# Flat high/rest split of the down-projection for the later duos, with adapter copies, stores and the tail of the pipeline rescheduled

A Trainium2 kernel in raw Bass, reviewed for correctness before it was run.

## The reference

~~~python
import numpy as np
import jax
import jax.numpy as jnp
def _softmax(x, axis=-1):
    return jax.nn.softmax(x, axis=axis)
def _gelu(x):
    return jax.nn.gelu(x, approximate=True)
def _silu(x):
    return jax.nn.silu(x)
def _sigmoid(x):
    return jax.nn.sigmoid(x)
def _layernorm(x, axis=-1, eps=1e-05):
    m = jnp.mean(x, axis=axis, keepdims=True)
    v = jnp.var(x, axis=axis, keepdims=True)
    return (x - m) / jnp.sqrt(v + eps)
def _scatter_add(tgt, idx, src, axis=0):
    return tgt.at[idx].add(src)
def _segment_sum(src, seg, n):
    return jax.ops.segment_sum(src, seg, n)
kernel_name = 'mk_cond_resid_d1_seqx_r4_3d6235'
def setup_inputs(seed: int=0):
    np.random.seed(seed)
    _w = jnp.asarray
    def _rec_inputs():
        import jax
        import jax.numpy as jnp
        _rk = jax.random.key(seed)
        x = -0.000125 + 0.9999 * jax.random.normal(jax.random.fold_in(_rk, 1), (64, 64, 1024), jnp.float32)
        _lenS = 64 - jax.random.randint(jax.random.fold_in(_rk, 7), (64,), 0, max(1, 64 // 4) + 1, jnp.int32)
        _lenS2 = 64 - jax.random.randint(jax.random.fold_in(_rk, 8), (64,), 0, max(1, 64 // 4) + 1, jnp.int32)
        itok_B_3_7 = jax.random.randint(jax.random.fold_in(_rk, 11), (64,), 3, 8, jnp.int32)
        return (x, itok_B_3_7)
    x, itok_B_3_7 = _rec_inputs()
    def _L0_cond_setup():
        import jax, jax.numpy as jnp
        import numpy as np
        RANK = 16
        ALPHA = 16.0
        SCALING = ALPHA / RANK
        N_ADAPTERS = 8
        IN_F = 1024
        OUT_F = 1024
        BATCH = 4
        SEQ = 512
        key = jax.random.key(seed)
        kx, ka, kb, ki = jax.random.split(key, 4)
        x = jax.random.normal(kx, (BATCH, SEQ, IN_F), dtype=jnp.float32)
        A = jax.random.normal(ka, (N_ADAPTERS, OUT_F, RANK), dtype=jnp.float32) * 0.02
        B = jax.random.normal(kb, (N_ADAPTERS, RANK, IN_F), dtype=jnp.float32) * 0.02
        adapter_ids = jax.random.randint(ki, (BATCH,), 0, N_ADAPTERS, dtype=jnp.int32)
        return {'x': x, 'A': A, 'B': B, 'adapter_ids': adapter_ids}
    _L0_cond_all = _L0_cond_setup()
    _L0_cond_in = {k: v for k, v in _L0_cond_all.items() if k in ('A', 'B')}
    del _L0_cond_all
    return {'x': x, 'itok_B_3_7': itok_B_3_7, 'L0_cond_A': _L0_cond_in['A'], 'L0_cond_B': _L0_cond_in['B']}
def reference(x, itok_B_3_7, L0_cond_A, L0_cond_B):
    import jax
    import jax.numpy as jnp
    def _L0_cond_ref(x, A, B, adapter_ids):
        import jax, jax.numpy as jnp
        import numpy as np
        RANK = 16
        ALPHA = 16.0
        SCALING = ALPHA / RANK
        N_ADAPTERS = 8
        IN_F = 1024
        OUT_F = 1024
        BATCH = 4
        SEQ = 512
        B_sel = B[adapter_ids]
        A_sel = A[adapter_ids]
        Bx = jnp.einsum('bni,bri->bnr', x, B_sel)
        out = jnp.einsum('bnr,bor->bno', Bx, A_sel)
        return out * SCALING
    x = x + _L0_cond_ref(x, L0_cond_A, L0_cond_B, itok_B_3_7)
    return x
_drawn_inputs = setup_inputs
def setup_inputs(seed=0):
    import zlib
    import numpy as np
    out = dict(_drawn_inputs(seed))
    spreads = {}
    factors = {}
    for name, (base, spread) in spreads.items():
        noise = np.random.default_rng([zlib.crc32(name.encode()), seed]).standard_normal(out[name].shape)
        drawn = base * np.exp(spread * noise) if base else spread * noise
        out[name] = jnp.asarray(drawn.astype(out[name].dtype))
    for name, factor in factors.items():
        out[name] = (out[name] * factor).astype(out[name].dtype)
    return out
~~~

## The kernel before

This version passed the check below.

~~~python
from contextlib import ExitStack
import numpy as np
import concourse.bass as bass
from concourse import mybir
def lora_kernel(nc: bass.Bass, x: bass.AP, ids: bass.AP, a_in: bass.AP, b_in: bass.AP, out: bass.AP):
    F32, F32R, I32 = mybir.dt.float32, mybir.dt.float32r, mybir.dt.int32
    ALU = mybir.AluOpType
    SEQS, SEQ, D = x.shape
    ADAPTERS, RANK, _ = b_in.shape
    P = 128
    CHUNKS = D // P
    PER_TILE = P // SEQ
    DUO_SEQS = 2 * PER_TILE
    DUOS = SEQS // DUO_SEQS
    TILES = 2 * DUOS
    BANK = 512
    HALF = CHUNKS // 2
    HALVES = D // BANK
    J = BANK // P
    QUAD = 2 * RANK
    K_UP = 4 * RANK
    UNITS = 4
    B_UNITS = 2
    A_BANKS = 5
    A_BANK_OF = (0, 1, 2, 3, 4, 0, 1, 2)
    A_BY_ACT = (1, 3, 5)
    A_BY_DVE = (0, 2, 4, 6, 7)
    B_HOME, A_HOME, PARTS_HOME, TURNED_HOME = TILES - 1, TILES - 2, TILES - 4, TILES - 6
    B_OWN = CHUNKS * RANK
    WARM_UPS = 21
    SQUARE = 2 * RANK
    PAIRS = ADAPTERS // 2
    PER_ROW = BANK // SQUARE
    SPLITS = 2
    PER_SPLIT = PAIRS // SPLITS
    rows = x.rearrange("s t d -> (s t) d").rearrange("(n p) d -> p n d", p=P)
    out_rows = out.rearrange("s t d -> (s t) d").rearrange("(n p) d -> p n d", p=P)
    LOADS = [(t, t + 1) for t in range(4)] + [(t, t + 2) for t in range(4, 10, 2)]
    LOADS += [(t, t + 4) for t in range(10, 30, 4)] + [(30, 32)]
    STORES_BY_ACT = {5: (0, 4), 7: (4, 8), 9: (8, 12)}
    STORES = [(12, 16)] + [(t, t + 2) for t in range(16, 24, 2)] + [(t, t + 1) for t in range(24, TILES)]
    LOAD_OF = {tile: n for n, (first, end) in enumerate(LOADS) for tile in range(first, end)}
    ctx = ExitStack()
    with ctx:
        def sb(name, shape, dt=F32):
            return ctx.enter_context(nc.sbuf_tensor(name, shape, dt))
        def pb(name, shape):
            return ctx.enter_context(nc.psum_tensor(name, shape, F32))
        def sem(name):
            return ctx.enter_context(nc.semaphore(name))
        x_all = sb("x_all", [P, TILES, D])
        id_row = sb("id_row", [1, SEQS], I32)
        b_table = sb("b_table", [P, ADAPTERS * B_OWN])
        a_table = sb("a_table", [P, ADAPTERS * BANK], F32R)
        ident = sb("ident", [P, P])
        twice = sb("twice", [P, P], F32R)
        x_t = [sb(f"x_t{i}", [P, CHUNKS, 2, P]) for i in range(2)]
        b_duo = [sb(f"b_duo{i}", [P, DUO_SEQS, CHUNKS, QUAD]) for i in range(2)]
        bx_parts = [sb(f"bx_parts{i}", [P, DUO_SEQS, P], F32R) for i in range(2)]
        a_duo = [sb(f"a_duo{i}", [P, DUO_SEQS, BANK], F32R) for i in range(2)]
        b_nat = x_all[:, B_HOME, :]
        a_nat = x_all[:, A_HOME, :]
        a_parts = x_all[:, PARTS_HOME:A_HOME, :].rearrange("p n d -> p (n d)")
        a_turned = x_all[:, TURNED_HOME:PARTS_HOME, :].rearrange("p n d -> p (n d)")
        a_rounded = a_duo[1]
        t_bank = [pb(f"t_bank{i}", [P, BANK]) for i in range(2)]
        bx_bank = [pb(f"bx_bank{i}", [P, BANK]) for i in range(2)]
        y_banks = [pb(f"y_banks{i}", [P, D]) for i in range(2)]
        ids_loaded = sem("ids_loaded")
        a_loaded = sem("a_loaded")
        b_loaded = sem("b_loaded")
        x_loaded = [sem(f"x_loaded{n}") for n in range(len(LOADS))]
        stored = sem("stored")
        ident_steps = sem("ident_steps")
        parts_zeroed = sem("parts_zeroed")
        twice_zeroed = sem("twice_zeroed")
        twice_filled = sem("twice_filled")
        a_high_done = sem("a_high_done")
        a_rest_done = sem("a_rest_done")
        a_turned_done = sem("a_turned_done")
        a_rounded_done = sem("a_rounded_done")
        t_filled = sem("t_filled")
        t_copied = sem("t_copied")
        a_filled = sem("a_filled")
        a_copied_act = sem("a_copied_act")
        a_copied_dve = sem("a_copied_dve")
        a_gathered = sem("a_gathered")
        b_gathered = sem("b_gathered")
        bx_done = sem("bx_done")
        high_done = sem("high_done")
        rest_done = sem("rest_done")
        parts_done = sem("parts_done")
        y_filled = sem("y_filled")
        y_drained = sem("y_drained")
        block = ctx.enter_context(nc.Block())
        def a_bank(a):
            n = A_BANK_OF[a]
            if n == A_BANKS - 1:
                return bx_bank[1][:, :]
            return y_banks[n % 2][:, n // 2 * BANK:(n // 2 + 1) * BANK]
        def a_raw(split):
            size = PER_SPLIT * PER_ROW * RANK
            return a_nat[:, split * size:(split + 1) * size].rearrange("p (l r) -> p l r", r=RANK)
        def a_part(split, part):
            size = PER_SPLIT * BANK
            return (a_parts[:, split * size:(split + 1) * size]
                    .rearrange("p (l t r) -> p l t r", t=2, r=RANK)[:, :, part, :])
        def a_columns(a):
            return a_table[:, a * BANK:(a + 1) * BANK].rearrange("k (i m) -> k i m", i=SQUARE)
        def a_filled_columns(a):
            return a_bank(a).rearrange("k (m i) -> k i m", i=SQUARE)
        def own_tokens(duo, first_row, end_row):
            blocks = (bx_parts[duo % 2][first_row:end_row, :, :]
                      .rearrange("k (t s) (b n) -> k t (s b) n", t=2, b=PER_TILE))
            return blocks[:, :, 0::PER_TILE + 1, :]
        @block.sync
        def _(sp):
            sp.dma_start(a_nat.rearrange("p (j w) -> p j w", j=PAIRS),
                         a_in.rearrange("a (b m) r -> (a b) (m r)", m=PER_ROW).rearrange("(j p) w -> p j w", j=PAIRS)
                         ).then_inc(a_loaded, 16)
            for n, (first, end) in enumerate(LOADS):
                if end > TURNED_HOME:
                    sp.wait_ge(t_filled, B_UNITS)
                    sp.wait_ge(a_rounded_done, PAIRS)
                sp.dma_start(x_all[:, first:end, :], rows[:, first:end, :]).then_inc(x_loaded[n], 16)
            for first, end in STORES:
                sp.wait_ge(y_drained, end)
                sp.dma_start(out_rows[:, first:end, :], x_all[:, first:end, :]).then_inc(stored, 16)
            sp.wait_ge(stored, 16 * (len(STORES) + len(STORES_BY_ACT)))
        @block.gpsimd
        def _(pool):
            nc.gpsimd.memset(ident[:, :], 0.0).then_inc(ident_steps, 1)
            pool.wait_ge(ident_steps, 1)
            nc.gpsimd.affine_select(out=ident[:, :], in_=ident[:, :], compare_op=ALU.not_equal, fill=1.0,
                                    base=0, pattern=[[-1, P]], channel_multiplier=1).then_inc(ident_steps, 1)
            for i in range(2):
                nc.gpsimd.memset(bx_parts[i][:, :, :].bitcast(F32), 0.0).then_inc(parts_zeroed, 1)
            nc.gpsimd.memset(twice[:, :].bitcast(F32), 0.0).then_inc(twice_zeroed, 1)
            pool.wait_ge(ids_loaded, 16)
            def adapters_of(duo):
                return nc.values_load_multi_w_load_instructions(
                    id_row[0:1, duo * DUO_SEQS:(duo + 1) * DUO_SEQS], engines=[pool.engine],
                    min_val=0, max_val=ADAPTERS - 1,
                    skip_runtime_bounds_check_because="the ids are indices of the adapters")[1]
            def round_a(j):
                pool.wait_ge(a_turned_done, j + 1)
                nc.gpsimd.tensor_copy(a_rounded[:, j, :], a_turned[:, j * BANK:(j + 1) * BANK]
                                      ).then_inc(a_rounded_done, 1)
            def gather_b(duo, adapters):
                if duo >= 2:
                    pool.wait_ge(bx_done, duo - 1)
                for k in range(DUO_SEQS):
                    last = nc.gpsimd.tensor_copy(b_duo[duo % 2][:, k, :, :].rearrange("p c (e r) -> p c e r", e=2),
                                                 b_table[:, bass.ds(adapters[k] * B_OWN, B_OWN)]
                                                 .rearrange("p (c r) -> p c r", c=CHUNKS).unsqueeze(2)
                                                 .to_broadcast([P, CHUNKS, 2, RANK]))
                last.then_inc(b_gathered, 1)
            def gather_a(duo, adapters):
                if duo >= 2:
                    pool.wait_ge(y_filled, 2 * (duo - 1))
                for k in range(DUO_SEQS):
                    last = nc.gpsimd.tensor_copy(a_duo[duo % 2][:, k, :],
                                                 a_table[:, bass.ds(adapters[k] * BANK, BANK)])
                last.then_inc(a_gathered, 1)
            here = adapters_of(0)
            for j in range(PAIRS):
                round_a(j)
                if j == PAIRS // 2 - 1:
                    pool.wait_ge(t_copied, B_UNITS)
                    gather_b(0, here)
            for duo in range(DUOS):
                if duo + 1 < DUOS:
                    after = adapters_of(duo + 1)
                    gather_b(duo + 1, after)
                if duo == 0:
                    pool.wait_ge(a_copied_act, len(A_BY_ACT))
                    pool.wait_ge(a_copied_dve, len(A_BY_DVE))
                gather_a(duo, here)
                here = after
        @block.tensor
        def _(pe):
            pe.wait_ge(ident_steps, 2)
            for _ in range(WARM_UPS):
                nc.tensor.transpose(t_bank[0][:, 0:P], ident[:, :], ident[:, :])
            pe.wait_ge(b_loaded, 16)
            for unit in range(B_UNITS):
                for c in range(HALF):
                    last = nc.tensor.transpose(bx_bank[unit][:, c * P:(c + 1) * P],
                                               b_nat[:, (unit * HALF + c) * P:(unit * HALF + c + 1) * P], ident[:, :])
                last.then_inc(t_filled, 1)
            def a_pair(j):
                pe.wait_ge(a_rounded_done, j + 1)
                if j == 0:
                    pe.wait_ge(twice_filled, PAIRS)
                for e in range(2):
                    before = A_BANK_OF[2 * j + e] if 2 * j + e >= A_BANKS else None
                    if before in A_BY_ACT:
                        pe.wait_ge(a_copied_act, A_BY_ACT.index(before) + 1)
                    if before in A_BY_DVE:
                        pe.wait_ge(a_copied_dve, A_BY_DVE.index(before) + 1)
                    half = slice(e * K_UP, (e + 1) * K_UP)
                    last = nc.tensor.matmul(a_bank(2 * j + e), twice[half, :], a_rounded[half, j, :],
                                            start=True, stop=True)
                last.then_inc(a_filled, 1)
            def transpose_unit(duo, unit):
                tile, half = unit // 2, unit % 2
                load = LOAD_OF[2 * duo + tile]
                if unit == 0 or half == 0 and load > LOAD_OF[2 * duo]:
                    pe.wait_ge(x_loaded[load], 16)
                if duo or unit >= 2:
                    pe.wait_ge(t_copied, B_UNITS + UNITS * duo + unit - 1)
                for c in range(HALF):
                    at = (half * HALF + c) * P
                    last = nc.tensor.transpose(t_bank[unit % 2][:, c * P:(c + 1) * P],
                                               x_all[:, 2 * duo + tile, at:at + P], ident[:, :])
                last.then_inc(t_filled, 1)
            def down(duo, first, end):
                if first == 0:
                    pe.wait_ge(b_gathered, duo + 1)
                    if duo == 1:
                        pe.wait_ge(a_copied_dve, A_BY_DVE.index(A_BANKS - 1) + 1)
                pe.wait_ge(t_copied, B_UNITS + UNITS * duo + (3 if end <= HALF else 4))
                for c in range(first, end):
                    for k in range(DUO_SEQS):
                        tile, s = k // PER_TILE, k % PER_TILE
                        last = nc.tensor.matmul(bx_bank[duo % 2][k * QUAD:(k + 1) * QUAD, 0:SEQ],
                                                b_duo[duo % 2][:, k, c, :],
                                                x_t[duo % 2][:, c, tile, s * SEQ:(s + 1) * SEQ],
                                                start=(c == 0), stop=(c == CHUNKS - 1))
                if end == CHUNKS:
                    last.then_inc(bx_done, 1)
            def up(duo):
                pe.wait_ge(a_gathered, duo + 1)
                pe.wait_ge(parts_done, duo + 1)
                for tile in range(2):
                    if duo == 0:
                        pe.wait_ge(a_copied_act, len(A_BY_ACT))
                        pe.wait_ge(a_copied_dve, len(A_BY_DVE))
                    else:
                        pe.wait_ge(y_drained, 2 * (duo - 1) + tile + 1)
                    for s in range(PER_TILE):
                        for h in range(HALVES):
                            ranks = slice(h * K_UP, (h + 1) * K_UP)
                            k = tile * PER_TILE + s
                            last = nc.tensor.matmul(y_banks[tile][:, h * BANK:(h + 1) * BANK],
                                                    bx_parts[duo % 2][ranks, k, :], a_duo[duo % 2][ranks, k, :],
                                                    start=(s == 0), stop=(s == PER_TILE - 1))
                    last.then_inc(y_filled, 1)
            transpose_unit(0, 0)
            transpose_unit(0, 1)
            transpose_unit(0, 2)
            transpose_unit(0, 3)
            a_pair(0)
            a_pair(1)
            for duo in range(DUOS):
                if duo + 1 < DUOS:
                    transpose_unit(duo + 1, 0)
                    transpose_unit(duo + 1, 1)
                if duo == 0:
                    a_pair(2)
                down(duo, 0, HALF)
                if duo == 0:
                    a_pair(3)
                if duo + 1 < DUOS:
                    transpose_unit(duo + 1, 2)
                    transpose_unit(duo + 1, 3)
                down(duo, HALF, CHUNKS)
                if duo:
                    up(duo - 1)
            up(DUOS - 1)
        @block.scalar
        def _(act):
            act.dma_start(b_nat, b_in.rearrange("a r i -> (a r) i")).then_inc(b_loaded, 16)
            act.dma_start(id_row[:, :], ids.rearrange("(o s) -> o s", o=1)).then_inc(ids_loaded, 16)
            def double_parts(duo):
                act.wait_ge(rest_done, duo + 1)
                nc.scalar.copy(own_tokens(duo, K_UP, 2 * K_UP),
                               own_tokens(duo, 0, K_UP)).then_inc(parts_done, 1)
            act.wait_ge(a_loaded, 16)
            for split in range(SPLITS):
                nc.scalar.copy(a_part(split, 0).bitcast(F32R), a_raw(split)).then_inc(a_high_done, 1)
            for unit in range(B_UNITS):
                act.wait_ge(t_filled, unit + 1)
                nc.scalar.copy(
                    b_table[:, :].rearrange("p (a c r) -> p c a r", a=ADAPTERS, c=CHUNKS)
                    [:, unit * HALF:(unit + 1) * HALF],
                    bx_bank[unit][:, :].rearrange("p (c a r) -> p c a r", c=HALF, a=ADAPTERS)).then_inc(t_copied, 1)
            def copy_x(duo, unit):
                tile, half = unit // 2, unit % 2
                act.wait_ge(t_filled, B_UNITS + UNITS * duo + unit + 1)
                nc.scalar.copy(x_t[duo % 2][:, half * HALF:(half + 1) * HALF, tile, :],
                               t_bank[unit % 2][:, :].rearrange("p (c n) -> p c n", c=HALF)).then_inc(t_copied, 1)
            def copy_a(a):
                act.wait_ge(a_filled, a // 2 + 1)
                nc.scalar.copy(a_columns(a), a_filled_columns(a)).then_inc(a_copied_act, 1)
            def split_high(duo):
                act.wait_ge(bx_done, duo + 1)
                if duo < 2:
                    act.wait_ge(parts_zeroed, duo + 1)
                else:
                    act.wait_ge(y_filled, 2 * (duo - 1))
                for k in range(DUO_SEQS):
                    s = k % PER_TILE
                    last = nc.scalar.copy(bx_parts[duo % 2][0:QUAD, k, s * SEQ:(s + 1) * SEQ],
                                          bx_bank[duo % 2][k * QUAD:(k + 1) * QUAD, 0:SEQ])
                last.then_inc(high_done, 1)
            for unit in range(UNITS):
                copy_x(0, unit)
            copy_a(A_BY_ACT[0])
            for duo in range(DUOS):
                if duo in STORES_BY_ACT:
                    first, end = STORES_BY_ACT[duo]
                    act.wait_ge(y_drained, end)
                    act.dma_start(out_rows[:, first:end, :], x_all[:, first:end, :]).then_inc(stored, 16)
                if duo + 1 < DUOS:
                    copy_x(duo + 1, 0)
                    copy_x(duo + 1, 1)
                if duo == 0:
                    copy_a(A_BY_ACT[1])
                if duo:
                    double_parts(duo - 1)
                if duo + 1 < DUOS:
                    copy_x(duo + 1, 2)
                    copy_x(duo + 1, 3)
                if duo == 0:
                    copy_a(A_BY_ACT[2])
                split_high(duo)
            double_parts(DUOS - 1)
        @block.vector
        def _(dve):
            for half in range(HALVES):
                dve.wait_ge(twice_zeroed, 1)
                dve.wait_ge(ident_steps, 2)
                for e in range(2):
                    quad = slice((2 * e + half) * SQUARE, (2 * e + half + 1) * SQUARE)
                    nc.vector.tensor_copy(twice[quad, half * K_UP:(half + 1) * K_UP].rearrange("p (e k) -> p e k", e=2),
                                          ident[quad, quad].unsqueeze(1).to_broadcast([SQUARE, 2, SQUARE])
                                          ).then_inc(twice_filled, 1)
            for split in range(SPLITS):
                dve.wait_ge(a_high_done, split + 1)
                nc.vector.tensor_tensor(a_part(split, 1).bitcast(F32R), a_raw(split), a_part(split, 0),
                                        ALU.subtract).then_inc(a_rest_done, 1)
                dve.wait_ge(a_rest_done, split + 1)
                for j in range(split * PER_SPLIT, (split + 1) * PER_SPLIT):
                    columns = slice(j * BANK, (j + 1) * BANK)
                    nc.vector.transpose(a_turned[:, columns], a_parts[:, columns]).then_inc(a_turned_done, 1)
            for a in A_BY_DVE:
                dve.wait_ge(a_filled, a // 2 + 1)
                nc.vector.tensor_copy(a_columns(a), a_filled_columns(a)).then_inc(a_copied_dve, 1)
            def split_rest(duo):
                dve.wait_ge(high_done, duo + 1)
                for k in range(DUO_SEQS):
                    s = k % PER_TILE
                    cols = slice(s * SEQ, (s + 1) * SEQ)
                    last = nc.vector.tensor_tensor(bx_parts[duo % 2][QUAD:K_UP, k, cols],
                                                   bx_bank[duo % 2][k * QUAD:(k + 1) * QUAD, 0:SEQ],
                                                   bx_parts[duo % 2][0:QUAD, k, cols], ALU.subtract)
                last.then_inc(rest_done, 1)
            def add_x(duo, tile):
                dve.wait_ge(y_filled, 2 * duo + tile + 1)
                here = x_all[:, 2 * duo + tile, :]
                product = y_banks[tile][:, :]
                nc.vector.tensor_tensor(here, product, here, ALU.add).then_inc(y_drained, 1)
            split_rest(0)
            for duo in range(1, DUOS):
                add_x(duo - 1, 0)
                split_rest(duo)
                add_x(duo - 1, 1)
            add_x(DUOS - 1, 0)
            add_x(DUOS - 1, 1)
def kernel(x, itok_B_3_7, L0_cond_A, L0_cond_B):
    import concourse.bacc as bacc
    from concourse.bass_utils import run_bass_kernel_spmd
    nc = bacc.Bacc("TRN2", target_bir_lowering=False, num_devices=1)
    arrays, args = {}, []
    for name, a in (("x", x), ("ids", itok_B_3_7), ("A", L0_cond_A), ("B", L0_cond_B)):
        a = np.ascontiguousarray(a)
        arrays[f"in_{name}"] = a
        args.append(nc.dram_tensor(f"in_{name}", a.shape, mybir.dt.from_np(a.dtype), kind="ExternalInput").ap())
    out = nc.dram_tensor("out_y", x.shape, mybir.dt.float32, kind="ExternalOutput").ap()
    lora_kernel(nc, *args, out)
    return run_bass_kernel_spmd(nc, [arrays], core_ids=[0]).results[0]["out_y"]
~~~

## The change

For duos 4 to 15 the change rounds the whole down-projection bank in one ScalarE copy and forms the remainder in one VectorE subtraction, instead of four small subtractions per duo. ScalarE then places the remainder into `bx_parts`, so `parts_done` can be signalled within the same trip. One adapter copy moves from ScalarE to VectorE, and the first half of `down(0)` runs before the last adapter pairs. Stores are regrouped, the last two up-projections are written out, and VectorE's last subtractions and additions are reordered to shorten the tail.

~~~diff
--- before.py
+++ after.py
@@ -22,24 +22,25 @@
     UNITS = 4
     B_UNITS = 2
     A_BANKS = 5
     A_BANK_OF = (0, 1, 2, 3, 4, 0, 1, 2)
-    A_BY_ACT = (1, 3, 5)
-    A_BY_DVE = (0, 2, 4, 6, 7)
+    A_BY_ACT = (1, 3)
+    A_BY_DVE = (0, 2, 4, 5, 6, 7)
     B_HOME, A_HOME, PARTS_HOME, TURNED_HOME = TILES - 1, TILES - 2, TILES - 4, TILES - 6
     B_OWN = CHUNKS * RANK
     WARM_UPS = 21
+    FLAT = tuple(range(4, DUOS))
     SQUARE = 2 * RANK
     PAIRS = ADAPTERS // 2
     PER_ROW = BANK // SQUARE
     SPLITS = 2
     PER_SPLIT = PAIRS // SPLITS
     rows = x.rearrange("s t d -> (s t) d").rearrange("(n p) d -> p n d", p=P)
     out_rows = out.rearrange("s t d -> (s t) d").rearrange("(n p) d -> p n d", p=P)
     LOADS = [(t, t + 1) for t in range(4)] + [(t, t + 2) for t in range(4, 10, 2)]
-    LOADS += [(t, t + 4) for t in range(10, 30, 4)] + [(30, 32)]
-    STORES_BY_ACT = {5: (0, 4), 7: (4, 8), 9: (8, 12)}
-    STORES = [(12, 16)] + [(t, t + 2) for t in range(16, 24, 2)] + [(t, t + 1) for t in range(24, TILES)]
+    LOADS += [(t, t + 4) for t in range(10, 30, 4)] + [(30, TILES)]
+    STORES_BY_ACT = {4: (0, 4), 7: (4, 8), 10: (8, 12)}
+    STORES = [(12, 18), (18, 22), (22, 24), (24, 26)] + [(t, t + 1) for t in range(26, TILES)]
     LOAD_OF = {tile: n for n, (first, end) in enumerate(LOADS) for tile in range(first, end)}
     ctx = ExitStack()
     with ctx:
         def sb(name, shape, dt=F32):
@@ -52,8 +53,10 @@
         id_row = sb("id_row", [1, SEQS], I32)
         b_table = sb("b_table", [P, ADAPTERS * B_OWN])
         a_table = sb("a_table", [P, ADAPTERS * BANK], F32R)
         ident = sb("ident", [P, P])
+        high_flat = sb("high_flat", [P, 2, SEQ], F32R)
+        rest_flat = sb("rest_flat", [P, 2, SEQ], F32R)
         twice = sb("twice", [P, P], F32R)
         x_t = [sb(f"x_t{i}", [P, CHUNKS, 2, P]) for i in range(2)]
         b_duo = [sb(f"b_duo{i}", [P, DUO_SEQS, CHUNKS, QUAD]) for i in range(2)]
         bx_parts = [sb(f"bx_parts{i}", [P, DUO_SEQS, P], F32R) for i in range(2)]
@@ -88,8 +91,11 @@
         b_gathered = sem("b_gathered")
         bx_done = sem("bx_done")
         high_done = sem("high_done")
         rest_done = sem("rest_done")
+        flat_high_done = sem("flat_high_done")
+        flat_rest_done = sem("flat_rest_done")
+        rest_copied = sem("rest_copied")
         parts_done = sem("parts_done")
         y_filled = sem("y_filled")
         y_drained = sem("y_drained")
         block = ctx.enter_context(nc.Block())
@@ -255,26 +261,57 @@
             for duo in range(DUOS):
                 if duo + 1 < DUOS:
                     transpose_unit(duo + 1, 0)
                     transpose_unit(duo + 1, 1)
+                down(duo, 0, HALF)
                 if duo == 0:
                     a_pair(2)
-                down(duo, 0, HALF)
-                if duo == 0:
                     a_pair(3)
                 if duo + 1 < DUOS:
                     transpose_unit(duo + 1, 2)
                     transpose_unit(duo + 1, 3)
                 down(duo, HALF, CHUNKS)
-                if duo:
+                if 0 < duo < DUOS - 1:
                     up(duo - 1)
-            up(DUOS - 1)
+            def product(bank, duo, k, h, start, stop):
+                ranks = slice(h * K_UP, (h + 1) * K_UP)
+                return nc.tensor.matmul(bank, bx_parts[duo % 2][ranks, k, :], a_duo[duo % 2][ranks, k, :],
+                                        start=start, stop=stop)
+            def last_up(duo, tile, bank):
+                for s in range(PER_TILE):
+                    for h in range(HALVES):
+                        last = product(bank[:, h * BANK:(h + 1) * BANK], duo, tile * PER_TILE + s, h,
+                                       s == 0, s == PER_TILE - 1)
+                last.then_inc(y_filled, 1)
+            before, end = DUOS - 2, DUOS - 1
+            pe.wait_ge(a_gathered, before + 1)
+            pe.wait_ge(parts_done, before + 1)
+            pe.wait_ge(y_drained, 2 * before - 1)
+            last_up(before, 0, y_banks[0])
+            pe.wait_ge(y_drained, 2 * before)
+            last_up(before, 1, y_banks[1])
+            pe.wait_ge(a_gathered, end + 1)
+            pe.wait_ge(parts_done, end + 1)
+            pe.wait_ge(y_drained, 2 * before + 1)
+            last_up(end, 0, y_banks[0])
+            pe.wait_ge(y_drained, 2 * before + 2)
+            last_up(end, 1, y_banks[1])
         @block.scalar
         def _(act):
             act.dma_start(b_nat, b_in.rearrange("a r i -> (a r) i")).then_inc(b_loaded, 16)
             act.dma_start(id_row[:, :], ids.rearrange("(o s) -> o s", o=1)).then_inc(ids_loaded, 16)
+            def copy_rest(duo):
+                act.wait_ge(flat_rest_done, FLAT.index(duo) + 1)
+                for k in range(DUO_SEQS):
+                    s = k % PER_TILE
+                    last = nc.scalar.copy(bx_parts[duo % 2][QUAD:K_UP, k, s * SEQ:(s + 1) * SEQ],
+                                          rest_flat[k * QUAD:(k + 1) * QUAD, duo % 2, :])
+                last.then_inc(rest_copied, 1)
             def double_parts(duo):
-                act.wait_ge(rest_done, duo + 1)
+                if duo in FLAT:
+                    act.wait_ge(rest_copied, FLAT.index(duo) + 1)
+                else:
+                    act.wait_ge(rest_done, duo + 1 - sum(d < duo for d in FLAT))
                 nc.scalar.copy(own_tokens(duo, K_UP, 2 * K_UP),
                                own_tokens(duo, 0, K_UP)).then_inc(parts_done, 1)
             act.wait_ge(a_loaded, 16)
             for split in range(SPLITS):
@@ -294,8 +331,12 @@
                 act.wait_ge(a_filled, a // 2 + 1)
                 nc.scalar.copy(a_columns(a), a_filled_columns(a)).then_inc(a_copied_act, 1)
             def split_high(duo):
                 act.wait_ge(bx_done, duo + 1)
+                if duo in FLAT:
+                    if duo - 2 in FLAT:
+                        act.wait_ge(flat_rest_done, FLAT.index(duo - 2) + 1)
+                    nc.scalar.copy(high_flat[:, duo % 2, :], bx_bank[duo % 2][:, 0:SEQ]).then_inc(flat_high_done, 1)
                 if duo < 2:
                     act.wait_ge(parts_zeroed, duo + 1)
                 else:
                     act.wait_ge(y_filled, 2 * (duo - 1))
@@ -316,17 +357,17 @@
                     copy_x(duo + 1, 0)
                     copy_x(duo + 1, 1)
                 if duo == 0:
                     copy_a(A_BY_ACT[1])
-                if duo:
+                if duo and duo - 1 not in FLAT:
                     double_parts(duo - 1)
                 if duo + 1 < DUOS:
                     copy_x(duo + 1, 2)
                     copy_x(duo + 1, 3)
-                if duo == 0:
-                    copy_a(A_BY_ACT[2])
                 split_high(duo)
-            double_parts(DUOS - 1)
+                if duo in FLAT:
+                    copy_rest(duo)
+                    double_parts(duo)
         @block.vector
         def _(dve):
             for half in range(HALVES):
                 dve.wait_ge(twice_zeroed, 1)
@@ -347,8 +388,15 @@
             for a in A_BY_DVE:
                 dve.wait_ge(a_filled, a // 2 + 1)
                 nc.vector.tensor_copy(a_columns(a), a_filled_columns(a)).then_inc(a_copied_dve, 1)
             def split_rest(duo):
+                if duo in FLAT:
+                    dve.wait_ge(flat_high_done, FLAT.index(duo) + 1)
+                    if duo - 2 in FLAT:
+                        dve.wait_ge(rest_copied, FLAT.index(duo - 2) + 1)
+                    nc.vector.tensor_tensor(rest_flat[:, duo % 2, :], bx_bank[duo % 2][:, 0:SEQ],
+                                            high_flat[:, duo % 2, :], ALU.subtract).then_inc(flat_rest_done, 1)
+                    return
                 dve.wait_ge(high_done, duo + 1)
                 for k in range(DUO_SEQS):
                     s = k % PER_TILE
                     cols = slice(s * SEQ, (s + 1) * SEQ)
@@ -361,12 +409,18 @@
                 here = x_all[:, 2 * duo + tile, :]
                 product = y_banks[tile][:, :]
                 nc.vector.tensor_tensor(here, product, here, ALU.add).then_inc(y_drained, 1)
             split_rest(0)
-            for duo in range(1, DUOS):
+            for duo in range(1, DUOS - 2):
                 add_x(duo - 1, 0)
                 split_rest(duo)
                 add_x(duo - 1, 1)
+            split_rest(DUOS - 2)
+            add_x(DUOS - 3, 0)
+            add_x(DUOS - 3, 1)
+            split_rest(DUOS - 1)
+            add_x(DUOS - 2, 0)
+            add_x(DUOS - 2, 1)
             add_x(DUOS - 1, 0)
             add_x(DUOS - 1, 1)
 def kernel(x, itok_B_3_7, L0_cond_A, L0_cond_B):
     import concourse.bacc as bacc
~~~

## The check

The check is the build for the chip, then a run in the instruction-level simulator with its race detector on. The run must end, and the outputs must be finite and agree with the reference within bounds. The ways it can end:

A. it passes
B. a data race: two accesses to the same memory (SBUF, PSUM or DRAM) that nothing orders, a PSUM bank conflict among them
C. a semaphore race: a wait that different increments can meet, or an increment or clear that is not ordered with a wait and can change what the wait sees
D. deadlock or hang: instructions wait on each other for ever, whether the build finds the cycle, the simulator stops, or the run times out
E. NaN or inf turns up in an output or on the way
F. wrong values: finite, but they differ from the reference by more than the check allows
G. a read of memory that was never written or still holds another tile's data, or an access out of bounds
H. the build refuses the kernel: no space, an operand or instruction that the hardware rules do not allow, or a check of the builder such as low-precision accumulation
I. the chip stops the program with an error

## The review, before the run

**Adapter table: safe.**
- `A_BY_ACT` yields 2 increments and `A_BY_DVE` yields 6. Pool and `up(0)` wait on the `len(...)` of each.
- Adapter 5 reuses bank 0 after `a_copied_dve >= 1`, adapter 6 bank 1 after `a_copied_act >= 1`, and adapter 7 bank 2 after `a_copied_dve >= 2`.
- `down(1)` waits for `a_copied_dve >= 3` before it overwrites adapter 4 in `bx_bank[1]`.
- Besides `t_copied`, which PE has already waited for, `down(0, 0, HALF)` needs only `b_gathered >= 1`. Pool produces that after `round_a(1)`, so moving it ahead of `a_pair(2)` makes no cycle.

**`high_flat`: safe.** ScalarE writes slot `duo % 2`, and VectorE reads it after `flat_high_done`. Reuse two duos later waits for `flat_rest_done` of `duo - 2`.

**`rest_flat`: safe.** VectorE writes it and ScalarE reads it after `flat_rest_done`. Reuse waits for `rest_copied` of `duo - 2`.

**`bx_parts`: safe.**
- `y_filled >= 2 * (duo - 1)` protects the slot from `up(duo - 2)`.
- For flat duos nothing waits on `high_done`. However, `double_parts` waits on `rest_copied`, carried by a later ScalarE instruction than the four high copies, so their writes are covered.
- `rest_done` gets 4 increments, and its waits ask for 1 to 4.

**`bx_bank`, PE writes against reads: safe.** `down(duo)` follows `up(duo - 2)`, which waited for `parts_done >= duo - 1`. That implies both engines finished reading the bank. `down(15)` is covered by `up(13)`.

**Tail: safe.**
- The loop runs `up(0)` to `up(13)`. The last four products wait for `y_drained` 27, 28, 29 and 30, the values the old `up` would have used.
- VectorE runs `split_rest(14)` before `add_x(13, ...)`, and ScalarE trip 14 needs only `y_filled >= 26`. Trip 15 needs 28, which `up(13)` supplies. No cycle is found.

**Stores: safe.** The ScalarE stores cover tiles 0–11, and the ten sync stores cover 12–31. The final wait is 16 × 13. The waits at trips 4, 7 and 10 ask for drains that earlier trips can produce.

**Space, shapes and numerics: safe.** SBUF use is about 194 KiB per partition, and PSUM still uses eight banks. The new copies are 32×64 or 128×64 on both sides. All 128 partitions of `bx_bank[:, 0:SEQ]` are written. The subtraction has one PSUM input. Rounding to float32r is as before, and copying the rounded remainder again does not alter it.

**Least trusted place: two engines reading one PSUM bank in flat duos.** `split_high` issues `nc.scalar.copy(high_flat[:, duo % 2, :], bx_bank[duo % 2][:, 0:SEQ]).then_inc(flat_high_done, 1)`. It then continues with four ScalarE copies from `bx_bank[duo % 2][k * QUAD:(k + 1) * QUAD, 0:SEQ]`.

Of that duo's increments, VectorE waits only for `flat_high_done`, then reads `bx_bank[duo % 2][:, 0:SEQ]` over all four quadrants. The four copies come after that increment. Their extra wait on `y_filled` says nothing about the subtraction, and VectorE does not wait for `high_done`.

The two streams are therefore unordered on the same bank and quadrants in each of 12 duos. With roughly 200 ns per instruction they overlap in practice. The old path was ordered, because VectorE waited for `high_done` after all four copies.

The bytes are only read, so an ordinary read/write race rule would stay silent. The Trainium skill's PSUM page, however, says that ScalarE and VectorE on one bank and quadrant collide even when both only read. No line closes this. Sourcing the four copies from `high_flat`, or making VectorE wait for `high_done`, would.

The remaining doubt is whether the race detector applies the bank rule to two reads. If it does not, everything else closes and the kernel passes.

Chances: A 40%, B 51%, C 1%, D 2%, E 0.5%, F 2%, G 0.5%, H 2%, I 1%.

Forecast: B

## The result

The version failed with a data race.

~~~text
PsumBankConflict: PSUM bank conflict (core 0): DVE READ(bx_bank0) and the earlier Activation READ(bx_bank0) both use PSUM bank 2, partitions 0-31, and nothing orders them: the earlier instruction is Activation instruction #55 and engine DVE is only synchronized with Activation instructions through #54. Two engines may not access one 2048-byte PSUM bank within the same 32-partition quadrant at the same time, reads included and whether or not their bytes overlap (here partitions 0-31 on Activation and 0-127 on DVE): the bank is one single-ported RAM per partition and the hardware does not arbitrate. On trn2 the NEFF runs to completion and NRT reports TRAINIUM_NC_ERROR_TYPE_PSUM_COLLISION (NRT_EXEC_COMPLETED_WITH_ERR, code 1004), a colliding read can return corrupted data and a colliding Activation or DVE write is mostly dropped; measured for every pairing of a PE write, an Activation read or write and a DVE read or write in one block, clean across quadrants and across banks. Order the two with a semaphore wait, or put them on different banks. (neuron-cc's scheduler fences such pairs, in a pass concourse does not run; Tile serializes the accesses to each PSUM bank.)
Prior Instruction I-2421 : ACT TensorCopy wait:S[y_filled]>=6 out=[dt.float32r@bx_parts0_set:[[512, 32], [1, 64]]] in=[dt.float32@bx_bank0_set:[[512, 32], [1, 64]]] 
Current Instruction I-2747 : DVE TensorTensor wait:S[flat_high_done]>=1 out=[dt.float32r@rest_flat_set:[[128, 128], [1, 64]]] in=[dt.float32@bx_bank0_set:[[512, 128], [1, 64]], dt.float32r@high_flat_set:[[128, 128], [1, 64]]] op=AluOpType.subtract  update:S[flat_rest_done]++1
~~~

## The repair

A later version passed the same check. Against the failing version:

~~~diff
--- before.py
+++ after.py
@@ -336,6 +336,7 @@
                     if duo - 2 in FLAT:
                         act.wait_ge(flat_rest_done, FLAT.index(duo - 2) + 1)
                     nc.scalar.copy(high_flat[:, duo % 2, :], bx_bank[duo % 2][:, 0:SEQ]).then_inc(flat_high_done, 1)
+                    act.wait_ge(flat_high_done, FLAT.index(duo) + 1)
                 if duo < 2:
                     act.wait_ge(parts_zeroed, duo + 1)
                 else:
@@ -343,7 +344,8 @@
                 for k in range(DUO_SEQS):
                     s = k % PER_TILE
                     last = nc.scalar.copy(bx_parts[duo % 2][0:QUAD, k, s * SEQ:(s + 1) * SEQ],
-                                          bx_bank[duo % 2][k * QUAD:(k + 1) * QUAD, 0:SEQ])
+                                          high_flat[k * QUAD:(k + 1) * QUAD, duo % 2, :] if duo in FLAT
+                                          else bx_bank[duo % 2][k * QUAD:(k + 1) * QUAD, 0:SEQ])
                 last.then_inc(high_done, 1)
             for unit in range(UNITS):
                 copy_x(0, unit)
~~~

## Which parts matter

Each of these was run through the same check:

- only the part of the repair at lines 339 to 339 (from `if duo < 2:`) of the failing version: failed with a data race, as before
- only the part of the repair at lines 346 to 346 (from `bx_bank[duo % 2][k * QUAD:(k + 1) * QUAD, 0:SEQ])`) of the failing version: failed with a data race ("RaceCondition: Single-core race (core 0) / READ(high_flat) without proper synchronization with prior op WRITE(high_flat) which is Activation instruction #54, but this READ is only synchronized with Activation instructions through #50. / Prior Instruction I-2419 : ACT TensorCopy wait:S[bx_done]>=5 out=[dt.float32r@high_flat_set:[[128, 128], [1, 64]]] in=[dt.float32@bx_bank0_set:[[512, 128], [1, 64]]]  update:S[flat_high_done]++1")

## Why

**The fault.** It lies in the flat duos and involves two instruction streams that read one PSUM bank.

ScalarE, in `split_high`, first issues `nc.scalar.copy(high_flat[:, duo % 2, :], bx_bank[duo % 2][:, 0:SEQ]).then_inc(flat_high_done, 1)`. It then goes on to the old loop, whose four copies still read `bx_bank[duo % 2][k * QUAD:(k + 1) * QUAD, 0:SEQ]`.

VectorE, in `split_rest`, waits for `flat_high_done` (and, from duo 6 on, for `rest_copied` of the duo two before) and then subtracts from `bx_bank[duo % 2][:, 0:SEQ]` over all 128 partitions. The increments it waits for come before the four copies, so nothing orders them with the subtraction. In the version before, VectorE waited for `high_done`, which the last of the four copies raises.

**The arithmetic of the message.** `y_filled>=6` is `2 * (duo - 1)` for duo 4, and `flat_high_done>=1` is `FLAT.index(4) + 1`. Both belong to duo 4, the first flat duo, and `4 % 2` gives `bx_bank0`. The Activation instruction named is #55, the k = 0 copy on partitions 0-31, which carries the `y_filled` wait. VectorE is synchronized only through #54. The second partial run names #54 as the write of `high_flat`, the one with `update:S[flat_high_done]++1`.

The `y_filled` wait does not separate the two. In PE order `up(2)` precedes `down(4, HALF, CHUNKS)`, so the wait is already met once `bx_done` reaches 5.

**The repair.** It has two parts, and both are needed.

- The new source, `high_flat[k * QUAD:(k + 1) * QUAD, duo % 2, :] if duo in FLAT`, takes the four copies off the bank. ScalarE then reads the bank once per flat duo, before `flat_high_done`, and VectorE reads it after. This removes the bank conflict. Alone it fails with a new race: a READ of `high_flat` is not synchronized with the WRITE, #54. VectorE waits for that write through `flat_high_done`, so the unsynchronized read must be ScalarE's own copy. The current instruction of that message is not printed.
- The new wait, `act.wait_ge(flat_high_done, FLAT.index(duo) + 1)`, makes ScalarE wait for its own write to complete. Alone it fails with a data race as before. It holds ScalarE until #54 is done and says nothing about when VectorE's subtraction ends.

Together they pass the whole check. This is a cure and not a silencing, because ScalarE's reads of the bank after `flat_high_done` are gone and the read-after-write that replaces them has a wait. The values stay the same: `high_flat` already holds the float32r rounding that the old copies produced from the bank.

The adapter redistribution, the moved `down(0, 0, HALF)`, the store grouping and the reordered tail are unchanged in the passing version and have nothing to do with the failure.

**Not settled.** The report covers only the first flat duo. The other eleven run the same lines and would have the same gap, but no run shows a report for them. Making VectorE wait for `high_done >= duo + 1` in the flat branch should also order the reads, at the price of a later subtraction; not run.

## On a chip

Yes, whenever the two reads overlap in time. The Trainium skill's PSUM page reports that a ScalarE read against a VectorE read on one bank and quadrant raises `PSUM_COLLISION` (status 1004), and that colliding readers mostly get wrong data. How often the streams would overlap in this kernel is not shown, though the code has nothing that keeps them apart.

## The review in hindsight

The review was right. The deciding step was placing `.then_inc(flat_high_done, 1)` before the four copies and noticing that "VectorE does not wait for `high_done`". It also saw that the `y_filled` wait says nothing about the subtraction. It kept 40% on a pass only because it doubted that the detector counts two reads. The tool text says "reads included".

One real flaw is in the proposed cure: "Sourcing the four copies from `high_flat`, or making VectorE wait for `high_done`, would." The first option alone was run and failed with a race on `high_flat`. That option does close the bank conflict, but the review did not mention the wait needed when a ScalarE copy reads what the copy before it wrote.

The kernel's own habit pointed the other way before any run. Pool waits for `ident_steps` after its own memset. VectorE waits for `a_rest_done`, which it raises itself, before it transposes `a_parts`. `double_parts` waits for `rest_copied`, a ScalarE increment on ScalarE.

## What to carry to other kernels

When a semaphore increment is moved earlier in an engine's stream, list every later access of that engine to the same PSUM bank and find what orders it with the waiter. Two reads on different engines count as a conflict when they share a bank and a quadrant and nothing orders them. When a copy's source is then moved to a buffer that the same engine has just written, add a wait on that write, because program order alone did not satisfy the check.
